# A change to a kernel

A Trainium2 kernel in Tile. Each change is traced through the code before it is run; then its result is given, and at the end why.

## The inputs

From the reference program:

~~~python
kernel_name = 'mk_sandwich_d2_jaxref_r8_7ec8b8'
~~~

The reference program's inputs, by name, type and shape:

~~~text
L0_attn_x: float32 [16, 256, 128]
L0_attn_in_proj_w: float32 [128, 512]
L0_attn_conv_w: float32 [256, 4]
L0_attn_conv_b: float32 [256]
L0_attn_x_proj_w: float32 [256, 40]
L0_attn_dt_proj_w: float32 [8, 256]
L0_attn_dt_proj_b: float32 [256]
L0_attn_A_log: float32 [256, 16]
L0_attn_D_param: float32 [256]
L0_attn_out_proj_w: float32 [256, 128]
L0_ffn_wq: float32 [128, 128]
L0_ffn_bq: float32 [128]
L0_ffn_wk: float32 [128, 128]
L0_ffn_bk: float32 [128]
L0_ffn_wv: float32 [128, 128]
L0_ffn_bv: float32 [128]
L0_ffn_wo: float32 [128, 128]
L0_ffn_bo: float32 [128]
L0_ffn_ln1_g: float32 [128]
L0_ffn_ln1_b: float32 [128]
L0_ffn_ln2_g: float32 [128]
L0_ffn_ln2_b: float32 [128]
L0_ffn_wr: float32 [128, 8]
L0_ffn_w1: float32 [8, 128, 512]
L0_ffn_b1: float32 [8, 512]
L0_ffn_w2: float32 [8, 512, 128]
L0_ffn_b2: float32 [8, 128]
L1_attn_W_qkv: float32 [128, 384]
L1_attn_b_qkv: float32 [384]
L1_attn_W_out: float32 [128, 128]
L1_attn_b_out: float32 [128]
L1_ffn_wqkv: float32 [2, 128, 1536]
L1_ffn_q_scale: float32 [2, 64]
L1_ffn_k_scale: float32 [2, 64]
L1_ffn_wo: float32 [2, 512, 128]
L1_ffn_ln_g: float32 [2, 128]
L1_ffn_ln_b: float32 [2, 128]
L1_ffn_w1: float32 [2, 128, 682]
L1_ffn_b1: float32 [2, 682]
L1_ffn_w2: float32 [2, 341, 128]
L1_ffn_b2: float32 [2, 128]
~~~

## The kernel

This version passes the check below. Parts that the changes do not touch are left out, as marked.

~~~python
from contextlib import ExitStack
import numpy as np
import concourse.bass as bass
import concourse.tile as tile
from concourse import mybir
from concourse._compat import with_exitstack
F32 = mybir.dt.float32
F32R = mybir.dt.float32r
BF16 = mybir.dt.bfloat16
I32 = mybir.dt.int32
AF = mybir.ActivationFunctionType
ALU = mybir.AluOpType
AX = mybir.AxisListType
PSUM = bass.MemoryType.PSUM
EPS = 1e-5
def host_constants():
    c = {}
    p = np.arange(128)
    sel8 = np.zeros((128, 8, 128), np.float32)
    for gi in range(8):
        for col in range(128):
            sel8[:, gi, col] = ((p % 64) // 8 == gi) & ((p % 8) == col // 16)
    c["c_sel8"] = sel8
    selT = np.zeros((128, 4, 32), np.float32)
    for j in range(4):
        selT[p, j, j * 8 + p // 16] = 1.0
    c["c_selT"] = selT
    c["c_ident"] = np.eye(128, dtype=np.float32)
    c["c_iota8"] = np.tile(np.arange(8, dtype=np.float32), (128, 1))
    sc0 = np.ones((128, 16, 5), np.float32)
    sc0[:, :, 0] = 0.0
    c["c_scan0"] = sc0
    c["c_off2"] = np.tile(np.array([[1, -1], [0, 1023]], np.float32), (128, 1, 1))
    sB = np.zeros((128, 2, 128), np.float32)
    for i in range(2):
        for col in range(128):
            sB[8 + 16 * i + col % 16, i, col] = sB[72 + 16 * i + col % 16, i, col] = 1.0
    c["c_selB"] = sB
    c["c_bd4"] = np.where((p[:, None] % 32) // 8 == np.arange(32)[None, :] // 8, 0.0, -1e30).astype(np.float32)
    o2 = np.zeros((128, 32), np.float32)
    o2[0:64, 0] = o2[64:128, 1] = 1.0
    c["c_ones2"] = o2
    c["c_zero"] = np.zeros((128, 256), np.float32)
    c["c_slot"] = (p[:, None] + 128 * np.arange(8)[None, :]).astype(np.float32)
    c["c_tri"] = np.triu(np.ones((128, 128), np.float32), 1)
    c["c_bd"] = (p[:, None] // 8 == np.arange(16)[None, :]).astype(np.float32)
    lm = np.full((128, 384), -1e30, np.float32)
    q, k = np.arange(128)[:, None], np.arange(256)[None, :]
    def ok(qi):
        win = qi // 64
        return (k <= qi) & (qi <= k + 64) & (k // 64 <= win) & (k // 64 >= win - 1)
# ... lines 52 to 54 left out
    c["c_lmask2"] = np.ascontiguousarray(lm2)
    f = np.float32
    half = np.arange(0, 64, 2, dtype=f)
    inv = (f(1.0) / np.power(f(10000.0), half / f(64))).astype(f)
    tt = np.arange(256, dtype=f)
    fr = tt[:, None] * inv[None, :]
    fr = np.concatenate([fr, fr], axis=-1)
    base = (half + f(0.4 * 64)) / f(1.4 * 64)
    sc = np.power(base[None, :], ((tt - f(128)) / f(32))[:, None])
    sc = np.concatenate([sc, sc], axis=-1)
    sg = np.where(np.arange(64) < 32, f(-1), f(1))[None, :]
    cos, sin = np.cos(fr), np.sin(fr) * sg
    rot = np.stack([cos * sc, sin * sc, cos / sc, sin / sc], axis=1).astype(f)
    rt = np.tile(rot.reshape(256, 2, 2, 64).transpose(3, 1, 2, 0), (2, 1, 1, 1))
    c["c_rotT"] = np.ascontiguousarray(rt)
# ... lines 70 to 77 left out
def sandwich_kernel(ctx, tc, t, stages=(1, 2, 3, 4, 5), NU=8):
    nc = tc.nc
    V, A, G, T, S = nc.vector, nc.scalar, nc.gpsimd, nc.tensor, nc.sync
    C = 1024
    per = ctx.enter_context(tc.tile_pool(name="per", bufs=1))
    dram = ctx.enter_context(tc.tile_pool(name="dram", bufs=1, space=bass.MemoryType.DRAM))
    def ldc(pool, name, shape, src, eng=None):
        x = pool.tile(shape, F32, tag=name, name=name)
        (eng or S).dma_start(x, src)
        return x
    def column(pool, name, src):
        return ldc(pool, name, [128, 1], src.rearrange("(p o) -> p o", o=1))
    A.preload_act_table_set("natural_log_exp_and_others")
    X = per.tile([128, 32, 128], F32, tag="X", name="X")
    xin = t["L0_attn_x"].rearrange("b (h p) d -> p (b h) d", p=128)
    for q in range(8):
        S.dma_start(X[:, 4 * q:4 * q + 4, :], xin[:, 4 * q:4 * q + 4, :])
    ident = ldc(per, "ident", [128, 128], t["c_ident"], A)
    LG = per.tile([128, 32, 8], F32, tag="LG", name="LG")
    IX = per.tile([128, 32, 2], F32, tag="IX", name="IX")
    LC = per.tile([128, 32, 2], F32, tag="LC", name="LC")
    MX = per.tile([128, 32, 2], F32, tag="MX", name="MX")
    iot = ldc(per, "iot", [128, 8], t["c_iota8"])
    cnt16 = per.tile([128, 16], F32, tag="cnt16", name="cnt16")
    V.memset(cnt16, 0.0)
    x2d = dram.tile([128, 32, 128], F32, tag="x2d", name="x2d")
    bufs = [dram.tile([8 * C, 128], F32, tag=f"buf{j}", name=f"buf{j}") for j in range(2)]
    ybuf = dram.tile([8 * C, 128], F32, tag="ybuf", name="ybuf")
    scat = []
    def rsqrt_eps(pool, var, n, tag, clip=False, shape=None):
        ve = pool.tile([128, n], F32, tag=tag + "ve", name=tag + "ve")
# ... lines 109 to 113 left out
        y = pool.tile([128, n], F32, tag=tag + "y", name=tag + "y")
        A.activation(y, ve, AF.Ln)
        A.activation(y, y, AF.Exp, scale=-0.5)
        q = pool.tile([128, n], F32, tag=tag + "q", name=tag + "q")
        V.tensor_tensor(q, y, y, ALU.mult)
        V.scalar_tensor_tensor(q, q, -0.5, ve, ALU.mult, ALU.mult)
        r = pool.tile([128, n], F32, tag=tag + "r", name=tag + "r")
        V.scalar_tensor_tensor(r, q, 1.5, y, ALU.add, ALU.mult)
        return r
    def row_stats(pool, srcs, tag):
        n = len(srcs)
        st = pool.tile([128, n, 6], F32, tag=tag + "st", name=tag + "st")
        mv = pool.tile([128, n, 2], F32, tag=tag + "mv", name=tag + "mv")
        for i, s in enumerate(srcs):
            V.bn_stats(st[:, i, :], s)
            V.bn_aggr(mv[:, i, :], st[:, i, :])
        return mv
    def scale_shift(pool, mv, r, n, tag):
        s = pool.tile([128, n], F32, tag=tag + "ss", name=tag + "ss")
        V.scalar_tensor_tensor(s, mv[:, :, 0], -1.0, r, ALU.mult, ALU.mult)
        return s
    def ln_coeffs(pool, srcs, tag):
        mv = row_stats(pool, srcs, tag)
        r = rsqrt_eps(pool, mv[:, :, 1], len(srcs), tag)
        return r, scale_shift(pool, mv, r, len(srcs), tag), mv
    def g_affine(out, in_, scale, shift):
        G.tensor_scalar(out, in_, scale, shift, ALU.mult, ALU.add)
    def transposes(dst, srcs):
        for i, s in enumerate(srcs):
            T.transpose(dst[:, 128 * i:128 * i + 128], s, ident)
    def pipeline(parts):
        steps = sorted(((a + (b - a) * i / n, k) for k, (a, b, n, _) in enumerate(parts) for i in range(n)))
        for _, k in steps:
            next(parts[k][3], None)
        for p in parts:
            assert next(p[3], "end") == "end"
    def phase1():
        with ExitStack() as pc:
            w = pc.enter_context(tc.tile_pool(name="mw", bufs=1))
            psg = pc.enter_context(tc.tile_pool(name="psg", bufs=2, space=PSUM))
            psy = pc.enter_context(tc.tile_pool(name="psy", bufs=1, space=PSUM))
            psm = pc.enter_context(tc.tile_pool(name="psm", bufs=1, space=PSUM))
            pss = pc.enter_context(tc.tile_pool(name="pss", bufs=2, space=PSUM))
            psa = pc.enter_context(tc.tile_pool(name="psa", bufs=2, space=PSUM))
            def ld(name, shape, src, eng=None):
                return ldc(w, name, shape, src, eng)
            def wt(name, shape, dt=F32):
                return w.tile(shape, dt, tag=name, name=name)
            setup = tc.tile_pool(name="mset", bufs=1)
# ... lines 163 to 178 left out
            wc = sp.tile([128, 4, 256], F32, tag="wc", name="wc")
            for k in range(4):
                V.tensor_tensor(wc[:, k, :], inw[:, 0:256], cwb[:, :, k], ALU.mult)
            def split(name, shape, src):
                hi, lo = wt(name + "h", shape, F32R), wt(name + "l", shape, F32R)
                A.copy(hi, src)
                V.tensor_tensor(lo, src, hi, ALU.subtract)
                return hi, lo
            wcs = split("wc", [128, 4, 256], wc)
            wzs = split("wz", [128, 256], inw[:, 256:512])
            dtws = split("dtw", [128, 256], dtw)
            selBf = ldc(sp, "selBf", [128, 2, 128], t["c_selB"])
            selB = wt("selB", [128, 2, 128], F32R)
            V.tensor_copy(selB, selBf)
            zf = ldc(sp, "zf", [128, 256], t["c_zero"])
            pjs = []
            for i in range(2):
                d = wt(f"pj{i}", [128, 512], F32R)
                for q in range(2):
                    V.tensor_copy(d[:, 256 * q:256 * q + 256], zf)
                pjs.append(d)
            pa = psm.tile([128, 512], F32, tag="m", name="pa")
            T.transpose(pa[:, 0:32], alog, ident[0:32, 0:32])
            aneg = wt("aneg", [128, 32])
            A.activation(aneg, pa[:, 0:32], AF.Exp)
            V.tensor_scalar(aneg, aneg, -1.0, None, ALU.mult)
            das = []
            for i in range(3):
                d = wt(f"da{i}", [128, 2, 256])
                G.memset(d, 0.0)
                das.append(d)
            xT, xL = (wt(nm, [128, 2, 259], F32R) for nm in ("xT", "xL"))
            for d in (xT, xL):
                V.tensor_copy(d[:, :, 0:3], zf[:, 0:6].rearrange("p (b t) -> p b t", b=2))
            aw = {nm: ld("aw" + nm, [128, 128], t["L0_ffn_w" + nm], A) for nm in "qkvo"}
            l1g, l1b = column(w, "l1g", t["L0_ffn_ln1_g"]), column(w, "l1b", t["L0_ffn_ln1_b"])
            l2g, l2b = column(w, "l2g", t["L0_ffn_ln2_g"]), column(w, "l2b", t["L0_ffn_ln2_b"])
            bcol = {nm: column(w, "ab" + nm, t["L0_ffn_b" + nm]) for nm in "qkv"}
            bo_bc = ld("bo_bc", [128, 128], t["L0_ffn_bo"].partition_broadcast(128))
            wr = ld("wr", [128, 8], t["L0_ffn_wr"])
            SC = 8 ** -0.5
            pb = psm.tile([128, 512], F32, tag="m", name="pb")
            for i, nm in enumerate("qkv"):
                T.matmul(pb[:, i:i + 1], aw[nm], l1b, start=True, stop=True)
            for i, nm in enumerate("qkv"):
                V.tensor_tensor(bcol[nm], bcol[nm], pb[:, i:i + 1], ALU.add)
            V.tensor_scalar(bcol["q"], bcol["q"], SC, None, ALU.mult)
            V.tensor_scalar(aw["q"], aw["q"], l1g, SC, ALU.mult, ALU.mult)
            V.tensor_scalar(aw["k"], aw["k"], l1g, None, ALU.mult)
            V.tensor_scalar(aw["v"], aw["v"], l1g, None, ALU.mult)
            onesf = wt("onesf", [128, 128])
            V.memset(onesf, 1.0)
            bvx, l2x = sp.tile([128, 128], F32, tag="bvx", name="bvx"), sp.tile([128, 128], F32, tag="l2x", name="l2x")
            V.tensor_scalar(bvx, onesf, bcol["v"], None, ALU.mult)
            V.tensor_scalar(l2x, onesf, l2b, None, ALU.mult)
            pb2 = psa.tile([128, 512], F32, tag="a", name="pb2")
            T.matmul(pb2[:, 0:128], bvx, aw["o"], start=True, stop=True)
            T.matmul(pb2[:, 128:136], l2x, wr, start=True, stop=True)
            V.tensor_tensor(bo_bc, bo_bc, pb2[:, 0:128], ALU.add)
            br_bc = wt("br_bc", [128, 8])
            V.tensor_copy(br_bc, pb2[:, 128:136])
            V.tensor_scalar(wr, wr, l2g, None, ALU.mult)
            Q4fs, K4fs = [], []
            for i in range(2):
                for lst, nm, val in ((Q4fs, "Q4f", 0.0), (K4fs, "K4f", 1.0)):
                    d = wt(f"{nm}{i}", [128, 4, 256])
                    G.memset(d, val)
                    lst.append(d)
            VXs = []
            for i in range(3):
                vx = wt(f"VX{i}", [128, 2, 16, 32])
                G.memset(vx, 0.0)
                G.memset(vx[:, :, :, 8:9], 1.0)
                VXs.append(vx)
            tri = ld("tri", [128, 128], t["c_tri"])
            sc0 = ld("sc0", [128, 16, 5], t["c_scan0"])
            off2 = ld("off2", [128, 2, 2], t["c_off2"])
            zt = wt("zt", [128, 1, 128])
            G.memset(zt, 0.0)
            for b in bufs:
                for q in range(8):
                    S.dma_start(b[C * q:C * q + C, :].rearrange("(p i) d -> p i d", p=128), zt.to_broadcast([128, 8, 128]))
            setup.__exit__(None, None, None)
            fk = pc.enter_context(tc.tile_pool(name="fk", bufs=2))
            ak = pc.enter_context(tc.tile_pool(name="ak", bufs=2))
            sm = pc.enter_context(tc.tile_pool(name="sm", bufs=2))
            nda = [0]
            def ft(name, shape=None, dt=F32, bufs=3):
                return fk.tile(shape or [128, 512], dt, tag="ftmp" if dt == F32 else "ftmpr", bufs=bufs, name=name)
            fronts = {}
            def front(u):
# ... lines 270 to 274 left out
                pT = psm.tile([128, 512], F32, tag="m", name="pT")
                transposes(pT, [xn[:, i, :] for i in range(4)])
                pTb = pT.rearrange("p (b t) -> p b t", b=2)
                A.copy(xT[:, :, 3:259], pTb)
                V.tensor_tensor(xL[:, :, 3:259], pTb, xT[:, :, 3:259], ALU.subtract)
                yield
                xz = fk.tile([128, 4, 512], F32, tag="xz", name="xz")
                for c in range(4):
                    px = psm.tile([128, 2, 256], F32, tag="m", name="px")
                    cs = slice(128 * (c % 2), 128 * (c % 2) + 128)
                    taps = [(wcs, k, slice(k, k + 256)) for k in range(4)] if c < 2 else [(wzs, None, slice(3, 259))]
                    mms = []
                    for (wh, wl), k, ts in taps:
                        wh, wl = (x[:, cs] if k is None else x[:, k, cs] for x in (wh, wl))
                        mms += [(wh, xT[:, :, ts]), (wh, xL[:, :, ts]), (wl, xT[:, :, ts])]
                    for n, (a, b) in enumerate(mms):
                        T.matmul(px, a, b, start=(n == 0), stop=(n == len(mms) - 1))
                    if c < 2:
                        A.activation(xz[:, c, :], px.rearrange("p b t -> p (b t)"), AF.Identity, bias=convb[:, c:c + 1])
                    else:
                        A.copy(xz[:, c, :], px.rearrange("p b t -> p (b t)"))
                    yield
                A.activation(xz, xz, AF.Silu)
                tc.keep_in_program_order(A.preload_act_table_set("natural_log_exp_and_others"))
                pd = psm.tile([128, 512], F32, tag="m", name="pd")
# ... lines 300 to 302 left out
                A.copy(pj[0:40], pd[0:40])
                V.tensor_tensor(pj[64:104], pd[0:40], pj[0:40], ALU.subtract)
                yield
                rep = []
                for i, nm in enumerate("BC"):
                    pb = psm.tile([128, 512], F32, tag="m", name="pb" + nm)
                    T.matmul(pb, selB[:, i, :], pj, start=True, stop=True)
                    rp = fk.tile([128, 512], F32, tag="rep" + nm, name="rep" + nm)
# ... lines 311 to 314 left out
                for dc in range(2):
                    pe = psm.tile([128, 512], F32, tag="m", name="pe")
# ... lines 317 to 323 left out
                    A.activation(e1, e1, AF.Ln, bias=1.0)
                    G.tensor_tensor(dt, dt, e1, ALU.add)
                    du = ft("du")
                    G.tensor_tensor(du, dt, xz[:, dc, :], ALU.mult)
                    for nm, src in (("t", dt), ("u", du)):
                        for h in range(2):
                            k = fk.tile([128, 512], F32R, tag=f"st{nm}{h}", bufs=2, name=f"st{nm}{h}")
                            r0 = slice(64 * h, 64 * h + 64)
                            A.copy(k[64 * h:64 * h + 64], src[r0])
                            if h == 0:
                                V.tensor_tensor(k[64:128], src[r0], k[0:64], ALU.subtract)
                            else:
                                V.tensor_tensor(k[0:64], src[r0], k[64:128], ALU.subtract)
                            stk[nm, dc, h] = k
                        yield
                fronts[u] = xz, rep, stk
            def loop(u):
                xz, rep, stk = fronts.pop(u)
                Xu = X[:, 4 * u:4 * u + 4, :]
                yg = fk.tile([128, 2, 512], F32, tag="yg", bufs=1, name="yg")
                for dc in range(2):
                    py = psy.tile([128, 512], F32, tag="y", name="py")
                    for j in range(4):
                        hcs = []
                        for ct in range(4):
                            gl = ct * 4 + j
                            g, half, gi = dc * 16 + gl, gl // 8, gl % 8
                            p1 = psg.tile([128, 2, 256], F32, tag="g", name="p1")
# ... lines 352 to 355 left out
                            p2 = psg.tile([128, 512], F32, tag="g", name="p2")
                            T.matmul(p2, sel8[:, gi, :], stk["u", dc, half], start=True, stop=True)
                            hh = fk.tile([128, 512], F32, tag="h", bufs=5, name="hh")
                            V.tensor_tensor(hh, p2, rep[0], ALU.mult)
                            V.tensor_tensor_scan(hh, da.rearrange("p b t -> p (b t)"), hh, 0.0, ALU.mult, ALU.add)
                            G.tensor_tensor(hh, hh, rep[1], ALU.mult)
                            hcs.append(hh)
                            yield
                        for ct in range(4):
# ... lines 365 to 367 left out
                po = psy.tile([128, 4, 128], F32, tag="y", name="po")
# ... lines 369 to 372 left out
                lno = fk.tile([128, 4, 128], F32, tag="h", bufs=5, name="lno")
                for i in range(4):
                    V.tensor_scalar(lno[:, i, :], po[:, i, :], mv[:, i, 0:1], r[:, i:i + 1], ALU.subtract, ALU.mult)
                G.tensor_tensor(Xu, Xu, lno, ALU.add)
            def at(name, shape=None, tag=None, dt=F32, bufs=2):
                return ak.tile(shape or [128, 256], dt, tag=tag or name, bufs=bufs, name=name)
            def pa(name, shape):
                return psa.tile(shape, F32, tag="a", name=name)
            heads = {}
            def attn_qkv(b):
                Q4f, K4f = Q4fs[b % 2], K4fs[b % 2]
                Xb = X[:, 2 * b:2 * b + 2, :]
                r, s, mv = ln_coeffs(sm, [Xb[:, i, :] for i in range(2)], "c")
                v2 = sm.tile([128, 2], F32, tag="v2", name="v2")
                V.tensor_tensor(v2, mv[:, :, 1], r, ALU.mult)
                V.tensor_tensor(v2, v2, r, ALU.mult)
                r1 = rsqrt_eps(sm, v2, 2, "d")
                rr = sm.tile([128, 2, 2], F32, tag="rr", name="rr")
                V.tensor_tensor(rr[:, 0, :], r, r1, ALU.mult)
                V.tensor_tensor(rr[:, 1, :], s, r1, ALU.mult)
                rs = sm.tile([128, 2, 2], F32, tag="rs1", bufs=5, name="rs1")
                V.tensor_copy(rs[:, 0, :], r)
                V.tensor_copy(rs[:, 1, :], s)
                hn = at("hn", [128, 2, 128], "atmp")
                for i in range(2):
                    A.activation(hn[:, i, :], Xb[:, i, :], AF.Identity, scale=rr[:, 0, i:i + 1], bias=rr[:, 1, i:i + 1])
                ph = pa("ph", [128, 256])
                transposes(ph, [hn[:, i, :] for i in range(2)])
                hT = at("hT", None, "atmp")
                A.copy(hT, ph)
                yield
                VX = VXs[b % 3]
                pq = pa("pq", [128, 2, 256])
                xq = at("xq", [128, 2, 256], "xq", bufs=1)
                for i, nm in enumerate("qk"):
                    T.matmul(pq[:, i, :], aw[nm], hT, start=True, stop=True)
                for i, nm in enumerate("qk"):
                    A.activation(xq[:, i, :], pq[:, i, :], AF.Identity, bias=bcol[nm])
                yield
                hi = at("hi", [128, 2, 256], "qhi", F32R, 1)
                lo = at("lo", [128, 2, 256], "qlo", F32R, 1)
                V.tensor_copy(hi, xq)
                V.tensor_tensor(lo, xq, hi, ALU.subtract)
                K4 = at("K4", [128, 4, 256], "K4", F32R, 3)
                Q4 = at("Q4", [128, 4, 256], "Q4", F32R)
                for i, (nm, f, d) in enumerate((("q", Q4f, Q4), ("k", K4f, K4))):
                    sd = dram.tile([16, 3, 8, 256], F32, tag="sd" + nm, bufs=2, name="sd" + nm)
                    for j, x in enumerate((hi, lo, hi) if i == 0 else (hi, hi, lo)):
                        S.dma_start(sd[:, j], x[:, i, :].bitcast(F32))
                    for r_ in range(4):
                        S.dma_start(f[32 * r_:32 * r_ + 24], sd.rearrange("(g r) j d t -> r (j d) g t", r=4)[r_])
                    G.tensor_scalar(d, f, 1.0, 0.0, ALU.mult, ALU.add)
                    yield
                pv = pa("pv", [128, 2, 128])
                for i in range(2):
                    T.matmul(pv[:, i, :], hT[:, 128 * i:128 * i + 128], aw["v"], start=True, stop=True)
                A.copy(VX[:, :, :, 0:8], pv.rearrange("p i (h d) -> p i h d", h=16))
                heads[b] = Q4, K4, rs
            def attn_max(b):
                Q4, K4, rs = heads[b]
                Q4f = Q4fs[b % 2]
                nmx = sm.tile([128, 2, 4, 4], F32, tag="nmx", name="nmx")
                for i in range(2):
                    for r_ in range(4):
                        for g in (0, 2):
                            pS = pss.tile([128, 2, 256], F32, tag="s", name="pS")
                            for k in range(2):
                                T.matmul(pS[:, k, :], Q4[32 * r_:32 * r_ + 24, g + k, 128 * i:128 * i + 128], K4[32 * r_:32 * r_ + 24, g + k, :], start=True, stop=True)
                            V.tensor_reduce(nmx[:, i, g:g + 2, r_], pS, AX.X, ALU.max, negate=True)
                            yield
                nm2 = sm.tile([128, 2, 16, 2], F32R, tag="nm2", name="nm2")
                nmf = nmx.rearrange("p i g r -> p i (g r)")
                V.tensor_copy(nm2[:, :, :, 0], nmf)
                V.tensor_tensor(nm2[:, :, :, 1], nmf, nm2[:, :, :, 0], ALU.subtract)
                pm = pa("pm", [32, 256])
                transposes(pm, [nm2[:, i].rearrange("p h j -> p (h j)").bitcast(F32) for i in range(2)])
                mT = at("mT", [32, 256], "atmp")
                A.copy(mT, pm)
                md = dram.tile([16, 2, 256], F32, tag="md", bufs=2, name="md")
                S.dma_start(md.rearrange("h j t -> (h j) t"), mT)
                for r_ in range(4):
                    S.dma_start(Q4f[32 * r_ + 24:32 * r_ + 26], md.rearrange("(g r) j t -> r j g t", r=4)[r_])
                Q4b = at("Q4b", [128, 4, 256], dt=F32R)
                G.tensor_scalar(Q4b, Q4f, 1.0, 0.0, ALU.mult, ALU.add)
                heads[b] = Q4b, K4, rs
            def attn_out(b, H2s):
                ho = 2 * (b % 2)
                if ho == 0:
                    H2s[b // 2] = ak.tile([128, 4, 128], F32, tag="H2", name="H2")
                H2 = H2s[b // 2]
                Q4b, K4, rs = heads.pop(b)
                VX = VXs[b % 3]
                ogs = [at("og", [128, 2, 256]) for _ in range(2)]
                for g in range(4):
                    po = pa("po", [128, 256])
                    es = []
                    for r_ in range(4):
                        pS = pss.tile([128, 2, 256], F32, tag="s", name="pST")
                        for kt in range(2):
                            T.matmul(pS[:, kt, :], K4[32 * r_:32 * r_ + 26, g, 128 * kt:128 * kt + 128], Q4b[32 * r_:32 * r_ + 26, g, :], start=True, stop=True)
                        e = ak.tile([128, 2, 256], F32, tag="E", bufs=5, name="E")
                        A.activation(e, pS, AF.Exp)
                        es.append(e)
                        yield
                    for kt in range(2):
                        for r_ in range(4):
                            T.matmul(po[32 * r_:32 * r_ + 32, :], VX[:, kt, 4 * g + r_, :], es[r_][:, kt, :], start=(kt == 0), stop=(kt == 1))
                    A.copy(ogs[g // 2][:, g % 2, :], po)
                    yield
                o = at("o", [128, 2, 16, 8], "otmp")
                for i in range(2):
                    pt = pa("pt", [128, 16, 32])
                    for g in range(4):
                        T.transpose(pt[:, 4 * g:4 * g + 4, :].rearrange("p r k -> p (r k)"), ogs[g // 2][:, g % 2, 128 * i:128 * i + 128], ident)
                    rc = sm.tile([128, 16], F32, tag="rc", name="rc")
                    V.reciprocal(rc, pt[:, :, 8])
                    V.tensor_tensor(o[:, i], pt[:, :, 0:8], rc[:, :, None].to_broadcast([128, 16, 8]), ALU.mult)
                pt2 = pa("pt2", [128, 256])
                transposes(pt2, [o[:, i].rearrange("p h d -> p (h d)") for i in range(2)])
                oT = at("oT", None, "otmp")
                A.copy(oT, pt2)
                yield
                xnb = at("xnb", [128, 2, 128], bufs=1)
                for i in range(2):
                    g_affine(xnb[:, i, :], X[:, 2 * b + i, :], rs[:, 0, i:i + 1], rs[:, 1, i:i + 1])
                G.tensor_tensor(xnb, xnb, bo_bc[:, None, :].to_broadcast([128, 2, 128]), ALU.add)
                pw = pa("pw", [128, 2, 128])
                for i in range(2):
                    T.matmul(pw[:, i, :], oT[:, 128 * i:128 * i + 128], aw["o"], start=True, stop=True)
                X2 = at("X2", [128, 2, 128], "otmp")
                V.tensor_tensor(X2, pw, xnb, ALU.add)
                S.dma_start(x2d[:, 2 * b:2 * b + 2, :], X2)
                yield
                r, s, _ = ln_coeffs(sm, [X2[:, i, :] for i in range(2)], "e")
                for i in range(2):
                    g_affine(H2[:, ho + i, :], X2[:, i, :], r[:, i:i + 1], s[:, i:i + 1])
                p3 = pa("p3", [128, 256])
                transposes(p3, [H2[:, ho + i, :] for i in range(2)])
                h2T = at("h2T", None, "otmp")
                A.copy(h2T, p3)
                pl = pa("pl", [128, 2, 8])
                for i in range(2):
                    T.matmul(pl[:, i, :], h2T[:, 128 * i:128 * i + 128], wr, start=True, stop=True)
                V.tensor_tensor(LG[:, 2 * b:2 * b + 2, :], pl, br_bc[:, None, :].to_broadcast([128, 2, 8]), ALU.add)
            def route(u, H2s):
                H2 = H2s.pop(u)
                us = slice(4 * u, 4 * u + 4)
                io = iot[:, None, :].to_broadcast([128, 4, 8])
                oh = sm.tile([128, 4, 2, 8], F32, tag="oh", name="oh")
                lg = LG[:, us, :]
                for j in range(2):
                    mx, ix = MX[:, us, j], IX[:, us, j]
                    V.tensor_reduce(mx, lg, AX.X, ALU.max)
                    q = sm.tile([128, 4, 8], F32, tag="rq", name="rq")
                    V.tensor_tensor(q, lg, mx[:, :, None].to_broadcast([128, 4, 8]), ALU.is_equal)
                    V.scalar_tensor_tensor(q, q, -8.0, io, ALU.mult, ALU.add)
                    V.tensor_reduce(ix, q, AX.X, ALU.min)
                    V.tensor_tensor(oh[:, :, j, :], q, ix[:, :, None].to_broadcast([128, 4, 8]), ALU.is_equal)
                    if j == 0:
                        lg = sm.tile([128, 4, 8], F32, tag="lg2", name="lg2")
                        V.scalar_tensor_tensor(lg, oh[:, :, 0, :], -3e38, LG[:, us, :], ALU.mult, ALU.add)
                ixs, lcs = IX[:, us, :], LC[:, us, :]
                V.tensor_scalar(ixs, ixs, 8.0, None, ALU.add)
                ohf = oh.rearrange("p i j e -> p (i j e)")
                pp = psa.tile([128, 2, 4, 16], F32, tag="a", name="pp")
                T.matmul(pp[:, 0].rearrange("p i e -> p (i e)"), tri, ohf, start=True, stop=True)
                T.matmul(pp[:, 1].rearrange("p i e -> p (i e)"), onesf, ohf, start=True, stop=True)
                arr = sm.tile([128, 16, 5], F32, tag="arr", name="arr")
                V.tensor_copy(arr[:, :, 0], cnt16)
                V.tensor_copy(arr[:, :, 1:5], pp[:, 1].rearrange("p i e -> p e i"))
                inc = sm.tile([128, 16, 5], F32, tag="inc", name="inc")
                V.tensor_tensor_scan(inc.rearrange("p e i -> p (e i)"), sc0.rearrange("p e i -> p (e i)"), arr.rearrange("p e i -> p (e i)"), 0.0, ALU.mult, ALU.add)
                V.tensor_copy(cnt16, inc[:, :, 4])
                loc = sm.tile([128, 4, 16], F32, tag="loc", name="loc")
                V.tensor_tensor(loc, pp[:, 0], inc[:, :, 0:4].rearrange("p e i -> p i e"), ALU.add)
                V.tensor_tensor(loc, loc, oh.rearrange("p i j e -> p i (j e)"), ALU.mult)
                V.tensor_reduce(lcs, loc.rearrange("p i (j e) -> p i j e", j=2), AX.X, ALU.add)
                v = sm.tile([128, 4, 2], F32, tag="rv", name="rv")
                V.tensor_scalar(v, lcs, float(C), -65536.0, ALU.is_lt, ALU.mult)
                sl = sm.tile([128, 4, 2], F32, tag="rs", name="rs")
                V.tensor_tensor(sl, lcs, off2[:, 0:1, :].to_broadcast([128, 4, 2]), ALU.mult)
                V.tensor_tensor(sl, sl, off2[:, 1:2, :].to_broadcast([128, 4, 2]), ALU.add)
                V.scalar_tensor_tensor(sl, ixs, float(C), sl, ALU.mult, ALU.add)
                si = sm.tile([128, 4, 2], I32, tag="si", bufs=3, name="si")
                V.scalar_tensor_tensor(si, v, 65536.0, sl, ALU.add, ALU.add)
                for i in range(4):
                    for j in range(2):
                        ins = G.indirect_dma_start(bufs[j][:], bass.IndirectOffsetOnAxis(ap=si[:, i, j:j + 1], axis=0), H2[:, i, :], None, bounds_check=8 * C - 1, oob_is_err=False)
                        for k in scat:
                            tc.declare_no_dep(ins.ins, k.ins, reason="distinct rows")
                        scat.append(ins)
                yield
            parts, H2 = [], {}
            AT = 3.01
            for u in range(NU):
                if 1 in stages:
                    parts.append((2 * u + -2, 2 * u + 0, 14, front(u)))
                    parts.append((2 * u, 2 * u + 2, 34, loop(u)))
                if 2 in stages:
                    for b in (2 * u, 2 * u + 1):
                        at_ = b + AT
                        parts.append((at_ + -1, at_ + -1 + 1, 5, attn_qkv(b)))
                        parts.append((at_ + 0, at_ + 0 + 1, 18, attn_max(b)))
                        parts.append((at_ + 1.5, at_ + 1.5 + 1.1, 25, attn_out(b, H2)))
                    parts.append((at_ + 1.5 + 1.2, at_ + 1.5 + 1.3, 2, route(u, H2)))
            pipeline(parts)
    def phase2():
        with ExitStack() as pc:
            w = pc.enter_context(tc.tile_pool(name="ew", bufs=1))
            wk = pc.enter_context(tc.tile_pool(name="ek", bufs=2))
            sm = pc.enter_context(tc.tile_pool(name="es", bufs=1))
            psm = pc.enter_context(tc.tile_pool(name="epsm", bufs=4, space=PSUM))
            psh = pc.enter_context(tc.tile_pool(name="epsh", bufs=4, space=PSUM))
            def s3(name, shape=None, dt=F32):
                return sm.tile(shape or [128, 32, 8], dt, tag=name, name=name)
            w1f = ldc(w, "w1f", [128, 8, 512], t["L0_ffn_w1"].rearrange("e c f -> c e f"), A)
            w2f = ldc(w, "w2f", [128, 8, 4, 128], t["L0_ffn_w2"].rearrange("e (k p) d -> p e k d", p=128), A)
            b1r = ldc(w, "b1r", [32, 128], t["L0_ffn_b1"].rearrange("e (k p) -> (e k) p", p=128))
            b2b = ldc(w, "b2b", [128, 8, 128], t["L0_ffn_b2"].rearrange("e d -> (e d)").partition_broadcast(128))
            g2c, b2c = column(w, "g2c", t["L0_ffn_ln2_g"]), column(w, "b2c", t["L0_ffn_ln2_b"])
            b1c = w.tile([128, 8, 4], F32, tag="b1c", name="b1c")
            sid = ldc(w, "sid", [128, 8], t["c_slot"])
            pb = psm.tile([128, 512], F32, tag="m", name="pb1")
            T.transpose(pb[:, 0:32], b1r, ident[0:32, 0:32])
            V.tensor_copy(b1c, pb[:, 0:32].rearrange("p (e k) -> p e k", e=8))
            pb2 = psm.tile([128, 512], F32, tag="m", name="pb2")
# ... lines 599 to 602 left out
            w1h = w.tile([128, 8, 512], F32R, tag="w1h", name="w1h")
            w1l = w.tile([128, 8, 512], F32R, tag="w1l", name="w1l")
            for e in range(8):
                V.tensor_scalar(w1h[:, e], w1f[:, e], g2c, None, ALU.mult)
                V.scalar_tensor_tensor(w1l[:, e], w1f[:, e], g2c, w1h[:, e], ALU.mult, ALU.subtract)
            n1 = cnt16[:, 0:8]
            m2 = s3("m2", [128, 8, 8])
            V.tensor_tensor(m2, sid[:, None, :].to_broadcast([128, 8, 8]), n1[:, :, None].to_broadcast([128, 8, 8]), ALU.is_ge)
            ybs = []
            for e in range(8):
                be = []
                for j in range(2):
                    b = wk.tile([128, 8, 128], F32, tag=f"be{j}", name=f"be{j}")
                    d = S.dma_start(b, bufs[j][C * e:C * e + C, :].rearrange("(i p) d -> p i d", p=128))
                    for k in scat:
                        tc.add_manual_dep(d.ins, k.ins.name, mybir.DependencyInfo(mybir.DependencyClass.Sync, mybir.DependencyReason.DATA), reason="rows are in place")
                    be.append(b)
                for i in range(8):
                    V.scalar_tensor_tensor(be[0][:, i, :], be[1][:, i, :], m2[:, e, i:i + 1], be[0][:, i, :], ALU.mult, ALU.add)
                ye = wk.tile([128, 8, 128], F32, tag="ye", name="ye")
                for hf in range(2):
                    pt = psm.tile([128, 512], F32, tag="m", name="pt")
                    transposes(pt, [be[0][:, 4 * hf + i, :] for i in range(4)])
                    xh = wk.tile([128, 512], F32R, tag="xh", name="xh")
                    xl = wk.tile([128, 512], F32R, tag="xl", name="xl")
                    A.copy(xh, pt)
                    V.tensor_tensor(xl, pt, xh, ALU.subtract)
                    hs = []
                    for k in range(4):
                        ph = psh.tile([128, 512], F32, tag="h", name="ph")
                        sl = slice(128 * k, 128 * k + 128)
                        T.matmul(ph, w1h[:, e, sl], xh, start=True, stop=False)
                        T.matmul(ph, w1h[:, e, sl], xl, start=False, stop=False)
                        T.matmul(ph, w1l[:, e, sl], xh, start=False, stop=True)
                        h = wk.tile([128, 512], F32, tag=f"hh{k}", name=f"hh{k}")
# ... lines 638 to 642 left out
                    py = psm.tile([128, 4, 128], F32, tag="m", name="py")
# ... lines 644 to 648 left out
            def bc8(x):
                return x[:, :, None].to_broadcast([128, 32, 8])
# ... lines 651 to 682 left out
            for u in range(NU):
                x2 = wk.tile([128, 4, 128], F32, tag="x2", name="x2")
                S.dma_start(x2, x2d[:, 4 * u:4 * u + 4, :])
                for i in range(4):
                    ti = 4 * u + i
                    for j, p in enumerate((p1, p2)):
                        y = wk.tile([128, 128], F32, tag="yy", bufs=8, name="yy")
# ... lines 690 to 696 left out
    def phase3():
        with ExitStack() as pc:
            w = pc.enter_context(tc.tile_pool(name="lw", bufs=1))
            psq = pc.enter_context(tc.tile_pool(name="lpq", bufs=2, space=PSUM))
            pss = pc.enter_context(tc.tile_pool(name="lps", bufs=3, space=PSUM))
            pso = pc.enter_context(tc.tile_pool(name="lpo", bufs=1, space=PSUM))
            psf = pc.enter_context(tc.tile_pool(name="lpf", bufs=2, space=PSUM))
            SC = 8 ** -0.5
            setup = tc.tile_pool(name="lset", bufs=1)
# ... lines 706 to 709 left out
            cwo = w.tile([128, 4, 4, 128], F32, tag="cwo", name="cwo")
# ... lines 711 to 721 left out
            selR = w.tile([16, 4, 128], F32R, tag="selR", name="selR")
            V.tensor_copy(selR, selRf)
            Ysh = []
            for i in range(2):
                d = w.tile([128, 4, 128], F32, tag=f"Ysh{i}", name=f"Ysh{i}")
                V.memset(d, 0.0)
                Ysh.append(d)
            ge = w.tile([128, 3, 512], F32, tag="ge", name="ge")
            V.memset(ge[:, 2, :], 0.0)
            def split(name, shape, src):
                hi = w.tile(shape, F32R, tag=name + "h", name=name + "h")
                lo = w.tile(shape, F32R, tag=name + "l", name=name + "l")
                A.copy(hi, src)
                V.tensor_tensor(lo, src, hi, ALU.subtract)
                return hi, lo
            L = []
            for l in range(2):
# ... lines 739 to 743 left out
                b1 = w.tile([128, 6], F32, tag=f"b1{l}", name=f"b1{l}")
                pb = psf.tile([128, 512], F32, tag="f", name="pb")
# ... lines 746 to 758 left out
                w2 = w.tile([128, 3, 128], F32, tag=f"w2{l}", name=f"w2{l}")
# ... lines 760 to 763 left out
                tabs = w.tile([128, 2, 2, 256], F32, tag=f"tab{l}", name=f"tab{l}")
                qs = sp.tile([128, 2, 2], F32, tag="qs", name="qs")
# ... lines 766 to 776 left out
            wk = pc.enter_context(tc.tile_pool(name="lk", bufs=1))
            sm = pc.enter_context(tc.tile_pool(name="ls", bufs=2))
            def sb(name, shape=None, tag=None, dt=F32, bufs=1):
                return wk.tile(shape or [128, 4, 128], dt, tag=tag or name, bufs=bufs, name=name)
            def st(name, shape, dt=F32):
                return sm.tile(shape, dt, tag=name, name=name)
            def pf(name, shape):
                return psf.tile(shape, F32, tag="f", name=name)
            def pq(name, shape):
                return psq.tile(shape, F32, tag="q", name=name)
            def norm4(dst, src, tag):
                r, s, _ = ln_coeffs(sm, [src[:, i, :] for i in range(4)], tag)
                for i in range(4):
                    g_affine(dst[:, i, :], src[:, i, :], r[:, i:i + 1], s[:, i:i + 1])
            Ys, QK, OT = {}, {}, {}
            def attn1(u):
# ... lines 793 to 857 left out
                yd = dram.tile([512, 128], F32, tag="yd", bufs=2, name="yd")
# ... lines 859 to 864 left out
            def begin(u):
                Y = Ys[u] = sb("Y", bufs=4)
                norm4(Y, X[:, 4 * u:4 * u + 4, :], "i")
                yield
            def finish(u):
                Y, Xu = Ys.pop(u), X[:, 4 * u:4 * u + 4, :]
                norm4(Y, Y, "j")
                G.tensor_tensor(Xu, Xu, Y, ALU.add)
                yield
            def shifted(ysh, Y):
                S.dma_start(ysh[:, :, 0:64], Y[:, :, 0:64])
                S.dma_start(ysh[1:128, :, 64:128], Y[0:127, :, 64:128])
                S.dma_start(ysh[0:1, 1::2, 64:128], Y[127:128, 0::2, 64:128])
            def hilo(src, n, pool, tag):
                pt = pool("pth", [128, 128 * n])
                transposes(pt, [src[:, i, :] for i in range(n)])
                hi, lo = (sb(x, [128, 128 * n], x + tag, F32R) for x in ("hi", "lo"))
                A.copy(hi, pt)
                V.tensor_tensor(lo, pt, hi, ALU.subtract)
                return hi, lo
            def mm3(out, lh, rh):
                T.matmul(out, lh[0], rh[0], start=True, stop=False)
                T.matmul(out, lh[0], rh[1], start=False, stop=False)
                T.matmul(out, lh[1], rh[0], start=False, stop=True)
# ... lines 889 to 896 left out
                def get(c):
                    pR = pf("pR", [128, 2, 256])
                    for k in range(2):
                        T.matmul(pR[:, k, :], selR[:, 2 * c + k, :], rT, start=True, stop=True)
                    return pR
                return get
            def qkv(b, l):
# ... lines 904 to 907 left out
                rq = sm.tile([128, 2, 8], F32, tag="rq", bufs=3, name="rq")
# ... lines 909 to 957 left out
            def inner(b, l):
# ... lines 959 to 963 left out
                for n in range(5):
                    if n < 4:
                        pp = [pss.tile([128, 2, 128], F32, tag="s", name="ps") for _ in range(2)]
# ... lines 967 to 973 left out
                        E = got[n] = sb("E", [128, 2, 2, 128], bufs=3)
# ... lines 975 to 978 left out
                    if n > 0:
                        c = n - 1
                        E = got.pop(c)
                        pt = pss.tile([128, 2, 2, 128], F32, tag="s", name="pte")
# ... lines 983 to 985 left out
                        if c % 2 == 0:
                            po = pso.tile([128, 2, 256], F32, tag="o", name="po")
# ... lines 988 to 1065 left out
_INS = [
# ... lines 1067 to 1074 left out
def kernel(**inputs):
    import concourse.bacc as bacc
    from concourse.bass_utils import run_bass_kernel_spmd
    nc = bacc.Bacc("TRN2", target_bir_lowering=False, num_devices=1)
    arrays = {n: np.ascontiguousarray(inputs[n]) for n in _INS}
    arrays.update(host_constants())
    aps = {n: nc.dram_tensor(n, a.shape, mybir.dt.from_np(a.dtype), kind="ExternalInput").ap() for n, a in arrays.items()}
    aps["out"] = nc.dram_tensor("out", (16, 256, 128), F32, kind="ExternalOutput").ap()
    with tile.TileContext(nc, schedule_with_timeline_sim=True) as tc:
        sandwich_kernel(tc, aps)
    r = run_bass_kernel_spmd(nc, [arrays], core_ids=[0])
    return r.results[0]["out"]
~~~

## The check

Each version is built for the chip and then run in the instruction-level simulator with its race detector on. The run must end, and the outputs must be finite and agree with the reference within bounds. A version can fail by a data race, a semaphore race, a deadlock, NaN or inf, wrong values, a read of memory that it has not written, or a refusal by the build. The simulator fills memory that was never written with NaN and refuses most reads of bytes that still belong to an earlier tile. Tile gives a tile its slot at its first write; tiles of one tag take their slots in the order in which the code first writes them, while other ready work may be reordered; a deadlock over slots is found when the kernel is built.

## Change 1, to the kernel above

~~~diff
--- before.py
+++ after.py
@@ -40,6 +40,7 @@
     o2 = np.zeros((128, 32), np.float32)
     o2[0:64, 0] = o2[64:128, 1] = 1.0
     c["c_ones2"] = o2
+    c["c_e2"] = (np.arange(32)[:, None] // 2 == np.arange(16)[None, :]).astype(np.float32)
     c["c_zero"] = np.zeros((128, 256), np.float32)
     c["c_slot"] = (p[:, None] + 128 * np.arange(8)[None, :]).astype(np.float32)
     c["c_tri"] = np.triu(np.ones((128, 128), np.float32), 1)
@@ -238,12 +239,13 @@
             br_bc = wt("br_bc", [128, 8])
             V.tensor_copy(br_bc, pb2[:, 128:136])
             V.tensor_scalar(wr, wr, l2g, None, ALU.mult)
-            Q4fs, K4fs = [], []
-            for i in range(2):
-                for lst, nm, val in ((Q4fs, "Q4f", 0.0), (K4fs, "K4f", 1.0)):
-                    d = wt(f"{nm}{i}", [128, 4, 256])
-                    G.memset(d, val)
-                    lst.append(d)
+            Qzs, K4s = [], []
+            for i in range(5):
+                d = wt(f"QK{i}", [128, 4, 4, 256] if i < 2 else [128, 4, 256])
+                G.memset(d, 0.0)
+                (Qzs if i < 2 else K4s).append(d)
+            e2 = wt("e2", [32, 16], F32R)
+            V.tensor_copy(e2, ldc(sp, "e2f", [32, 16], t["c_e2"]))
             VXs = []
             for i in range(3):
                 vx = wt(f"VX{i}", [128, 2, 16, 32])
@@ -380,7 +382,7 @@
                 return psa.tile(shape, F32, tag="a", name=name)
             heads = {}
             def attn_qkv(b):
-                Q4f, K4f = Q4fs[b % 2], K4fs[b % 2]
+                Qz, K4 = Qzs[b % 2], K4s[b % 3]
                 Xb = X[:, 2 * b:2 * b + 2, :]
                 r, s, mv = ln_coeffs(sm, [Xb[:, i, :] for i in range(2)], "c")
                 v2 = sm.tile([128, 2], F32, tag="v2", name="v2")
@@ -403,41 +405,37 @@
                 yield
                 VX = VXs[b % 3]
                 pq = pa("pq", [128, 2, 256])
-                xq = at("xq", [128, 2, 256], "xq", bufs=1)
                 for i, nm in enumerate("qk"):
                     T.matmul(pq[:, i, :], aw[nm], hT, start=True, stop=True)
-                for i, nm in enumerate("qk"):
-                    A.activation(xq[:, i, :], pq[:, i, :], AF.Identity, bias=bcol[nm])
-                yield
                 hi = at("hi", [128, 2, 256], "qhi", F32R, 1)
                 lo = at("lo", [128, 2, 256], "qlo", F32R, 1)
-                V.tensor_copy(hi, xq)
-                V.tensor_tensor(lo, xq, hi, ALU.subtract)
-                K4 = at("K4", [128, 4, 256], "K4", F32R, 3)
-                Q4 = at("Q4", [128, 4, 256], "Q4", F32R)
-                for i, (nm, f, d) in enumerate((("q", Q4f, Q4), ("k", K4f, K4))):
+                for i, nm in enumerate("qk"):
+                    A.activation(hi[:, i, :], pq[:, i, :], AF.Identity, bias=bcol[nm])
+                for i, nm in enumerate("qk"):
+                    V.scalar_tensor_tensor(lo[:, i, :], pq[:, i, :], bcol[nm], hi[:, i, :], ALU.add, ALU.subtract)
+                yield
+                for i, nm in enumerate("qk"):
                     sd = dram.tile([16, 3, 8, 256], F32, tag="sd" + nm, bufs=2, name="sd" + nm)
                     for j, x in enumerate((hi, lo, hi) if i == 0 else (hi, hi, lo)):
                         S.dma_start(sd[:, j], x[:, i, :].bitcast(F32))
                     for r_ in range(4):
-                        S.dma_start(f[32 * r_:32 * r_ + 24], sd.rearrange("(g r) j d t -> r (j d) g t", r=4)[r_])
-                    G.tensor_scalar(d, f, 1.0, 0.0, ALU.mult, ALU.add)
+                        rows = slice(32 * r_, 32 * r_ + 24)
+                        S.dma_start(Qz[rows, r_] if i == 0 else K4[rows], sd.rearrange("(g r) j d t -> r (j d) g t", r=4)[r_])
                     yield
                 pv = pa("pv", [128, 2, 128])
                 for i in range(2):
                     T.matmul(pv[:, i, :], hT[:, 128 * i:128 * i + 128], aw["v"], start=True, stop=True)
                 A.copy(VX[:, :, :, 0:8], pv.rearrange("p i (h d) -> p i h d", h=16))
-                heads[b] = Q4, K4, rs
+                heads[b] = Qz.bitcast(F32R), K4.bitcast(F32R), rs
             def attn_max(b):
-                Q4, K4, rs = heads[b]
-                Q4f = Q4fs[b % 2]
+                Qz, K4, rs = heads[b]
                 nmx = sm.tile([128, 2, 4, 4], F32, tag="nmx", name="nmx")
                 for i in range(2):
                     for r_ in range(4):
                         for g in (0, 2):
                             pS = pss.tile([128, 2, 256], F32, tag="s", name="pS")
                             for k in range(2):
-                                T.matmul(pS[:, k, :], Q4[32 * r_:32 * r_ + 24, g + k, 128 * i:128 * i + 128], K4[32 * r_:32 * r_ + 24, g + k, :], start=True, stop=True)
+                                T.matmul(pS[:, k, :], Qz[:, r_, g + k, 128 * i:128 * i + 128], K4[:, g + k, :], start=True, stop=True)
                             V.tensor_reduce(nmx[:, i, g:g + 2, r_], pS, AX.X, ALU.max, negate=True)
                             yield
                 nm2 = sm.tile([128, 2, 16, 2], F32R, tag="nm2", name="nm2")
@@ -446,21 +444,15 @@
                 V.tensor_tensor(nm2[:, :, :, 1], nmf, nm2[:, :, :, 0], ALU.subtract)
                 pm = pa("pm", [32, 256])
                 transposes(pm, [nm2[:, i].rearrange("p h j -> p (h j)").bitcast(F32) for i in range(2)])
-                mT = at("mT", [32, 256], "atmp")
+                mT = at("mT", [32, 256], "mT", F32R)
                 A.copy(mT, pm)
-                md = dram.tile([16, 2, 256], F32, tag="md", bufs=2, name="md")
-                S.dma_start(md.rearrange("h j t -> (h j) t"), mT)
-                for r_ in range(4):
-                    S.dma_start(Q4f[32 * r_ + 24:32 * r_ + 26], md.rearrange("(g r) j t -> r j g t", r=4)[r_])
-                Q4b = at("Q4b", [128, 4, 256], dt=F32R)
-                G.tensor_scalar(Q4b, Q4f, 1.0, 0.0, ALU.mult, ALU.add)
-                heads[b] = Q4b, K4, rs
+                heads[b] = Qz, K4, rs, mT
             def attn_out(b, H2s):
                 ho = 2 * (b % 2)
                 if ho == 0:
                     H2s[b // 2] = ak.tile([128, 4, 128], F32, tag="H2", name="H2")
                 H2 = H2s[b // 2]
-                Q4b, K4, rs = heads.pop(b)
+                Qz, K4, rs, mT = heads.pop(b)
                 VX = VXs[b % 3]
                 ogs = [at("og", [128, 2, 256]) for _ in range(2)]
                 for g in range(4):
@@ -469,7 +461,9 @@
                     for r_ in range(4):
                         pS = pss.tile([128, 2, 256], F32, tag="s", name="pST")
                         for kt in range(2):
-                            T.matmul(pS[:, kt, :], K4[32 * r_:32 * r_ + 26, g, 128 * kt:128 * kt + 128], Q4b[32 * r_:32 * r_ + 26, g, :], start=True, stop=True)
+                            T.matmul(pS[:, kt, :], K4[:, g, 128 * kt:128 * kt + 128], Qz[:, r_, g, :], start=True, stop=False)
+                            h = 4 * g + r_
+                            T.matmul(pS[:, kt, :], e2[:, h:h + 1].to_broadcast([32, 128]), mT, start=False, stop=True)
                         e = ak.tile([128, 2, 256], F32, tag="E", bufs=5, name="E")
                         A.activation(e, pS, AF.Exp)
                         es.append(e)
@@ -571,10 +565,10 @@
                 if 2 in stages:
                     for b in (2 * u, 2 * u + 1):
                         at_ = b + AT
-                        parts.append((at_ + -1, at_ + -1 + 1, 5, attn_qkv(b)))
-                        parts.append((at_ + 0, at_ + 0 + 1, 18, attn_max(b)))
-                        parts.append((at_ + 1.5, at_ + 1.5 + 1.1, 25, attn_out(b, H2)))
-                    parts.append((at_ + 1.5 + 1.2, at_ + 1.5 + 1.3, 2, route(u, H2)))
+                        parts.append((at_ + -1, at_ + -1 + 0.6, 5, attn_qkv(b)))
+                        parts.append((at_ + -0.4, at_ + -0.4 + 0.6, 18, attn_max(b)))
+                        parts.append((at_ + 0.2, at_ + 0.2 + 0.8, 25, attn_out(b, H2)))
+                    parts.append((at_ + 0.2 + 0.8 + 0.1, at_ + 0.2 + 0.8 + 0.2, 2, route(u, H2)))
             pipeline(parts)
     def phase2():
         with ExitStack() as pc:
~~~

### Trace

1. Hunks in order.
 - A host constant `c_e2` [32,16] is added.
 - `Q4fs`/`K4fs` become two `Qzs` of [128,4,4,256], three `K4s` of [128,4,256], all memset to 0, and `e2` [32,16] F32R.
 - `attn_qkv` drops `xq`, writes `hi` and `lo` straight from PSUM `pq`, and DMAs into `Qz[rows, r_]` and `K4[rows]`. The Pool copies `Q4`/`K4` go.
 - `attn_max` uses full 128-row matmuls. `mT` gets its own tag (bufs 2, F32R), and `md` and `Q4b` go.
 - `attn_out` adds the maxima with a second matmul, `e2` against `mT`.
 - The four `parts.append` intervals are shortened.

2. New names. `arrays.update(host_constants())` turns every constant into a DRAM input, so `t["c_e2"]` exists with shape (32,16). `ldc(sp, "e2f", [32, 16], ...)` runs before `setup.__exit__`, and `sp` is used just above for `bvx`. `V.tensor_copy(e2, ...)` writes all 32×16 before any matmul reads it. Nothing printed still uses `Q4fs`, `K4fs` or `md`.

3. Do all rows of the wide operands hold written data? For `r_`=0 the DMA fills `Qz` partitions 0..23 of block 0; for `r_`=3 it fills 96..119 of block 3. All other bytes stay 0 from `G.memset(d, 0.0)`. `K4` rows 0..23, 32..55, 64..87 and 96..119 are written by the four DMAs, and rows such as 24..31 stay 0. A matmul over 128 rows with `Qz[:, 3, g]` thus sums only rows 96..119, every other product being finite times 0. That is head 4g+3, as before.

4. DMA shapes. `sd.rearrange("(g r) j d t -> r (j d) g t", r=4)[r_]` is [24,4,256]; `Qz[rows, r_]` is [24,4,256] and `K4[rows]` the same. The row order (hi, lo, hi) against (hi, hi, lo) still gives hi·hi + lo·hi + hi·lo.

5. `hi`/`lo` from PSUM. ScalarE writes hi = round(pq + bcol) into F32R. VectorE then computes (pq + bcol) − hi, with one tensor input in PSUM and one in SBUF. The Trainium skill's PSUM page permits one PSUM tensor input per VectorE instruction; two would read the second as zeros. Here the second tensor is `hi` in SBUF, starting at partition 0. Both engines reading `pq` in one bank would collide if concurrent, but `lo` depends on `hi`, and Tile orders two engines on one bank.

6. Is the max term right? `nm2` row order is (h j) with h = 4g + r, so `pm` rows 2h and 2h+1 hold high and low parts of the negated maximum, columns 128·i + p. `e2[k,h]` is 1 where k//2 == h. The stationary `e2[:, h:h+1].to_broadcast([32, 128])` times `mT` [32,256] adds −max(q) to each of the 128 keys. For g=0, r_=0 it selects rows 0 and 1; for g=3, r_=3, h=15, rows 30 and 31. `nm2` is already F32R, so the F32R copy into `mT` loses no more than the removed Pool copy did.

7. Accumulation bits. `pS` [128,2,256] is one 2 KiB bank. Order: kt=0 start, kt=0 add, kt=1 start, kt=1 add. The Trainium skill's PSUM page states that a `first_mm` clears the bits of the whole bank in its quadrants. Does the kt=1 start cut the kt=0 sum? By then the kt=0 group has its second matmul, and data is not cleared. The order holds because two TensorE accesses to one bank keep queue order under Tile, and matmuls finish in program order.

8. Row tiles. The first matmul spans rows 0..127 and the second rows 0..31, both into one bank. Could they be two row tiles running side by side? They overlap in row group 0, so they are not disjoint tiles of one mode. The printed phase 3 code also runs F32R matmuls of few rows (`selR`, 16 partitions). A zero-step stationary reads 128 copies of one written column, an ordinary access pattern along the free dimension.

9. F32R views of F32 memory. `Qz.bitcast(F32R)` and `K4.bitcast(F32R)` hand the matmul memory written by F32 DMA and memset, where the old code passed through a Pool copy into an F32R tile. Values: the bytes come from `hi`/`lo`, already rounded, and 0 is exact, so the product is unchanged. Would the builder insist on a rounding producer? The Trainium skill does not say. The same diff still rounds `e2` by a copy, which leaves a doubt. No printed line establishes a refusal.

10. Order of parts. For b: qkv steps run at b+2.01 to b+2.49, max from b+2.61 to about b+3.14 (17 calls of 18), out from b+3.21 with 23 calls (22 yields) within 25, the last near b+3.91. So `heads[b]` has 3 entries at max and 4 at out. The `attn_qkv` yields number 1+1+2, five calls. `loop(u)` ends before 2u+2, and qkv(2u) starts at 2u+2.01. Route for u is at 2u+5.11, after out(2u+1) ends near 2u+4.91.

11. Reuse. `Qzs[b % 2]` is rewritten by qkv(b+2) from b+4.25, after out(b) in code order; Tile waits on the reading matmuls. `K4s[b % 3]` and `VXs[b % 3]` have more slack. Bitcast views are of the same tiles, so the accesses are tracked.

12. Slots. `mT` with 2 buffers: mT(b+2) is first written at b+5.14, long after out(b). `psa` tiles (`pq`, `pm`, `po`) are written and consumed within one step. `pss` has 2 buffers: each `pS` is drained in its own step by `tensor_reduce` or `Exp`. `E` needs 4 of 5 before `po` frees them. Outs do not overlap: out(b+1) starts at b+4.21. No circular wait appears.

13. Space in bytes per partition. Removed: 16384 (Q4f, K4f) + 2048 (xq) + 12288 (K4) + 8192 (Q4) + 8192 (Q4b) = 47104. Added: 32768 + 12288 + 64 (e2) + 2048 (mT) = 47168. Growth is 64 bytes before padding; the total cannot be formed from the printed lines. During setup `w` is larger by 28 KiB, but `fk` and `ak` are not yet open.

14. Weighing. Values, slots, accumulation and order close. The riskiest new access is the matmul reading `Qz.bitcast(F32R)`; its bytes are covered by the memset and by DMAs of rounded `hi`/`lo`. A build refusal of that view is the chief remaining risk, unsupported by a printed line. The forecast is a pass.

Verdict before the run: it passes the check (chance of passing: 66 in 100).

### Result

The version passed the check.

## Why change 1 passed

A near version produced NaN or inf:

~~~text
NonfiniteError: dt.float32@pST_1901_set:[[512, 128], [1, 512]]_acted has 626 nonfinite elements, 0.9552001953125%
~~~

From that version to this one:

~~~diff
--- before.py
+++ after.py
@@ -566,8 +566,8 @@
                     for b in (2 * u, 2 * u + 1):
                         at_ = b + AT
-                        parts.append((at_ + -1, at_ + -1 + 1, 5, attn_qkv(b)))
-                        parts.append((at_ + 0, at_ + 0 + 1, 18, attn_max(b)))
-                        parts.append((at_ + 1.5, at_ + 1.5 + 1.1, 25, attn_out(b, H2)))
-                    parts.append((at_ + 1.5 + 1.2, at_ + 1.5 + 1.3, 2, route(u, H2)))
+                        parts.append((at_ + -1, at_ + -1 + 0.6, 5, attn_qkv(b)))
+                        parts.append((at_ + -0.4, at_ + -0.4 + 0.6, 18, attn_max(b)))
+                        parts.append((at_ + 0.2, at_ + 0.2 + 0.8, 25, attn_out(b, H2)))
+                    parts.append((at_ + 0.2 + 0.8 + 0.1, at_ + 0.2 + 0.8 + 0.2, 2, route(u, H2)))
             pipeline(parts)
     def phase2():
~~~

The deciding place is the reuse of `Qzs[b % 2]`. Block b+2 rewrites by DMA the same rows that `attn_out(b)` still reads through `Qz[:, r_, g, :]`. `pipeline` fixes the code order, and Tile's dependencies follow that order.

In this version the last such read of block b comes at its `at_` + 0.2 + 0.8·18/25 = `at_` + 0.776. The q DMA of block b+2 comes in its third call, at `at_` + 2 − 1 + 0.6·2/5 = `at_` + 1.24. The line `parts.append((at_ + 0.2, at_ + 0.2 + 0.8, 25, attn_out(b, H2)))` thus puts every read before the overwrite.

The near version differs only in these intervals. There the q DMA of block b+2 falls at `at_` + 1.4, and `attn_out(b)` starts at `at_` + 1.5. It therefore takes the scores of the later block's q and adds block b's negated maxima from `mT`. Scores above the subtracted maximum can overflow `A.activation(e, pS, AF.Exp)`. The message names `pST_1901_set..._acted` with 626 nonfinite elements, which fits, though it does not name the DMA. In the original kernel `Q4b` was a separate copy, so the late schedule was safe there. The deciding rule comes from the code: a shared buffer's reads must precede its next write in code order.

On a chip. No chip run of this version is shown, and a pass in the simulator leaves that open.

The trace in hindsight. The forecast was right. Step 11 decided it: q is rewritten from b+4.25, and by the intervals the last read falls at b+3.786. Step 14 ranked the bitcast view as riskiest instead, although the near run shows that the schedule carried the risk.

Step 1 is false in "The four `parts.append` intervals are shortened": three shrink, to 0.6, 0.6 and 0.8, while route's keeps its length of 0.1 and only moves.

The result settles the doubts of steps 9 and 13: the F32R views and the space were accepted by the build. Step 11's claim that bitcast accesses are tracked rested on a guess about the builder. The calls and times of step 10 and the byte sums of step 13 recount correctly.

To carry over. When a change removes a private copy and lets later stages read a buffer that alternates by block, place the last read and the next write of that buffer on the pipeline's timetable and check that the read comes first in code order.
